# A change to a kernel

A Trainium2 kernel in raw Bass for eight cores. Each change is traced through the code before it is run; then its result is given, and at the end why.

## The inputs

From the reference program:

~~~python
kernel_name = 'mk_prb_d1_jaxref_1024_a4d800'
def setup_inputs(seed: int = 0):
    np.random.seed(seed)
    _w = jnp.asarray
    def _L0_attn_setup():
        import jax, jax.numpy as jnp
        import numpy as np
        B, S, H = (2, 8192, 1024)
        NUM_HEADS = 16
        HEAD_DIM = H // NUM_HEADS
        KERNEL = 7
        DILATION = 1
        SCALE = 1.0 / np.sqrt(HEAD_DIM)
        key = jax.random.key(seed)
        ks = jax.random.split(key, 9)
        init = 0.02
        return {'hidden_states': jax.random.normal(ks[0], (B, S, H), dtype=jnp.float32), 'w_q': jax.random.normal(ks[1], (H, H), dtype=jnp.float32) * init, 'b_q': jnp.zeros((H,), dtype=jnp.float32), 'w_k': jax.random.normal(ks[2], (H, H), dtype=jnp.float32) * init, 'b_k': jnp.zeros((H,), dtype=jnp.float32), 'w_v': jax.random.normal(ks[3], (H, H), dtype=jnp.float32) * init, 'b_v': jnp.zeros((H,), dtype=jnp.float32), 'w_o': jax.random.normal(ks[4], (H, H), dtype=jnp.float32) * init, 'b_o': jnp.zeros((H,), dtype=jnp.float32)}
    _L0_attn_in = _L0_attn_setup()
    def _L0_ffn_setup():
        import jax, jax.numpy as jnp
        import numpy as np
        EPS = 1e-05
        @jax.custom_vjp
        def ste_quantize(w):
            scale = jnp.maximum(jnp.mean(jnp.abs(w)), EPS)
            return jnp.clip(jnp.round(w / scale), -1.0, 1.0)
        def _ste_fwd(w):
            return (ste_quantize(w), None)
        def _ste_bwd(_, g):
            return (g,)
        ste_quantize.defvjp(_ste_fwd, _ste_bwd)
        key = jax.random.key(seed)
        k1, k2 = jax.random.split(key)
        x = jax.random.normal(k1, (8, 8192, 1024), dtype=jnp.float32)
        weight = jax.random.normal(k2, (1024, 1024), dtype=jnp.float32) * 0.02
        return {'x': x, 'weight': weight}
    _L0_ffn_in = _L0_ffn_setup()
    _d = {
        "L0_attn_hidden_states": _L0_attn_in["hidden_states"],
        "L0_attn_w_q": _L0_attn_in["w_q"],
        "L0_attn_b_q": _L0_attn_in["b_q"],
        "L0_attn_w_k": _L0_attn_in["w_k"],
        "L0_attn_b_k": _L0_attn_in["b_k"],
        "L0_attn_w_v": _L0_attn_in["w_v"],
        "L0_attn_b_v": _L0_attn_in["b_v"],
        "L0_attn_w_o": _L0_attn_in["w_o"],
        "L0_attn_b_o": _L0_attn_in["b_o"],
        "L0_ffn_weight": _L0_ffn_in["weight"],
    }
    _x0 = _d["L0_attn_hidden_states"]
    _d["L0_attn_hidden_states"] = jax.random.normal(jax.random.fold_in(jax.random.key(seed), 1), (2, 16384, 1024), dtype=_x0.dtype)
    del _x0
    return _d
~~~

## The kernel

This version passes the check below.

~~~python
import contextlib
import ml_dtypes
import numpy as np
import concourse.bass as bass
import concourse.mybir as mybir
from concourse.bass_utils import run_bass_kernel_spmd
F32 = mybir.dt.float32
BF16 = mybir.dt.bfloat16
AF = mybir.ActivationFunctionType
ALU = mybir.AluOpType
AX = mybir.AxisListType
H = 1024
NC = 8
OWN = 4096
TQ = 122
KW = 128
NW = 34
BW = 4
NB = 9
NT = OWN // 128
NXT = 33
ROWS = 128 * NXT
RING = 1536
XW = 2048
XEND = 1968
AR = 384
NEG = -1.0e30
TQB = BW * TQ
KB = 496
K1 = 4
def n_q(b):
    return min(TQB, OWN - TQB * b)
def n_k(b):
    return n_q(b) + 6
def last_tile(b):
    return (TQB * b + n_k(b) - 1) // 128
def last_window(t):
    return (128 * t + 127) // TQ
def out_step(t):
    return last_window(t) + 1
def out_tile(s):
    return next((t for t in range(NT) if out_step(t) == s), None)
def half(w, hf):
    return 2 * w + hf + 1
def qk_of(s):
    b, j = divmod(s + 5, BW)
    return (b, 2 * j) if 2 <= b < NB else None
def x_tile(s):
    return s + 9 if s + 9 < NXT else None
def build_program():
    nc = bass.Bass("TRN2", target_bir_lowering=False)
    x_h = nc.dram_tensor("x", [ROWS, H], F32, kind="ExternalInput").ap()
    w_h = {n: nc.dram_tensor(n, [H, H], F32, kind="ExternalInput").ap() for n in ("wq", "wk", "wo", "wft")}
    w_h["wv"] = nc.dram_tensor("wv", [256, 4 * H], F32, kind="ExternalInput").ap()
    bias_h = nc.dram_tensor("bias", [128, 24], F32, kind="ExternalInput").ap()
    bo_h = nc.dram_tensor("bo", [128, H], F32, kind="ExternalInput").ap()
    id_h = nc.dram_tensor("idm", [128, 128], BF16, kind="ExternalInput").ap()
    mk_h = nc.dram_tensor("mk", [128, 3 * KW], F32, kind="ExternalInput").ap()
    out_h = nc.dram_tensor("out", [OWN, H], F32, kind="ExternalOutput").ap()
    NR = 2
    with contextlib.ExitStack() as st:
        def sb(name, cols, dt):
            return st.enter_context(nc.sbuf_tensor(name, [128, cols], dt))
        def ps(name, cols):
            return st.enter_context(nc.psum_tensor(name, [128, cols], F32))
        def sem(name):
            return st.enter_context(nc.semaphore("s_" + name))
        w_b = {n: sb(n + "_b", 8 * H, BF16) for n in ("wq", "wk", "wv", "wo", "wft")}
        xnt = sb("xnt", 8 * XW, BF16)
        qt = [sb(f"qt{k}", 8 * TQB, BF16) for k in range(2)]
        kt = [sb(f"kt{k}", 8 * KB, BF16) for k in range(2)]
        v_sb = [sb(f"v{k}", H, BF16) for k in range(2)]
        x_sb = [sb(f"x{k}", H, F32) for k in range(3)]
        xn = [sb(f"xn{k}", H, BF16) for k in range(2)]
        sm = [sb(f"sm{k}", 8 * KW, F32) for k in range(2)]
        en = [sb(f"en{k}", 8 * KW, BF16) for k in range(2)]
        et = [[sb(f"et{k}{hf}", 8 * KW, BF16) for hf in range(2)] for k in range(2)]
        att = sb("att", 8 * AR, BF16)
        xr = [sb(f"xr{k}", H, F32) for k in range(NR)]
        brow = sb("brow", H, F32)
        neg = [sb(f"neg{k}", H, BF16) for k in range(2)]
        idm = sb("idm_sb", 128, BF16)
        mk = sb("mk_sb", 3 * KW, F32)
        bias = sb("bias_sb", 24, F32)
        bq8 = sb("bq8", 8, F32)
        ones = sb("ones", 128, F32)
        cst = sb("cst", 2, F32)
        bst = [sb(f"bst{k}", 12, F32) for k in range(2)]
        mv = [sb(f"mv{k}", 4, F32) for k in range(2)]
        nmx = [sb(f"nmx{k}", 8, F32) for k in range(2)]
        den = [sb(f"den{k}", 8, F32) for k in range(2)]
        rec = [sb(f"rec{k}", 8, F32) for k in range(2)]
        wab = sb("wab", 16, F32)
        p_p, p_s, p_f, p_a = ps("p_p", 1536), ps("p_s", 1024), ps("p_f", 1024), ps("p_a", 512)
        p_t = p_f[:, :].bitcast(BF16)
        xnt_c = xnt[:, :].rearrange("p (c n) -> p c n", c=8, n=XW)
        wf32 = ([xnt_c[:, 2 * k:2 * k + 2, 1024:2048].bitcast(F32) for k in range(4)]
                + [att[:, 0:2 * H].bitcast(F32).rearrange("p (a n) -> p a n", a=2, n=512),
                   brow[:, :].rearrange("p (a n) -> p a n", a=2, n=512)]
                + [xr[k][:, :].rearrange("p (a n) -> p a n", a=2, n=512) for k in range(2)])
        x_mem = [x_sb[0], x_sb[1], x_sb[2], sm[0], sm[1]]
        x_slot = [i if i < 5 else i - 5 if i < 8 else (i - 8) % 3 for i in range(NXT)]
        x_use = [sum(x_slot[j] == x_slot[i] for j in range(i + 1)) for i in range(NXT)]
        x_prev = [max((j for j in range(i) if x_slot[j] == x_slot[i]), default=None) for i in range(NXT)]
        s_x = [sem(f"x{k}") for k in range(5)]
        s_xr = [sem(f"xr{k}") for k in range(NR)]
        s_st = [sem(f"st{k}") for k in range(NR)]
        s_wq = [sem(f"wq{c}") for c in range(8)]
        s_wk = [sem(f"wk{c}") for c in range(8)]
        s_wv = [sem(f"wv{c}") for c in range(4)]
        s_wo = [sem(f"wo{c}") for c in range(4)]
        s_wf = [sem(f"wf{k}") for k in range(8)]
        s_et = [[sem(f"et{k}{hf}") for hf in range(2)] for k in range(2)]
        s_xt = [sem(f"xt{k}") for k in range(2)]
        s_xd = [sem(f"xd{k}") for k in range(2)]
        s_idm, s_bias, s_mk, s_bo = sem("idm"), sem("bias"), sem("mk"), sem("bo")
        s_cst, s_bq8, s_en0 = sem("cst"), sem("bq8"), sem("en0")
        s_stat, s_mv, s_ln, s_rstd, s_xn = sem("stat"), sem("mv"), sem("ln"), sem("rstd"), sem("xn")
        s_txn, s_xnt = sem("txn"), sem("xnt")
        s_qj, s_kj, s_vj = sem("qj"), sem("kj"), sem("vj")
        s_qe, s_ke, s_ve = sem("qe"), sem("ke"), sem("ve")
        s_s, s_add, s_nmx, s_exp, s_rec, s_en = (sem("s"), sem("add"), sem("nmx"), sem("exp"),
                                                 sem("rec"), sem("en"))
        s_av, s_att, s_f, s_o, s_out, s_xrb = (sem("av"), sem("att"), sem("f"), sem("o"),
                                               sem("out"), sem("xrb"))
        s_wad, s_wsum, s_wtot, s_wsc, s_wthr = (sem("wad"), sem("wsum"), sem("wtot"),
                                                       sem("wsc"), sem("wthr"))
        s_wdn, s_tern, s_ka, s_half, s_last = (sem("wdn"), sem("tern"), sem("ka"), sem("half"), sem("last"))
        block = st.enter_context(nc.Block())
        def xcols(k, u, n):
            return xnt[:, k * XW + u % RING:k * XW + u % RING + n]
        def p_out(t):
            return p_f if t < NT - 1 else p_s
        def heads(t, n=TQ):
            return t[0:n, :].rearrange("p (h n) -> p h n", h=8, n=KW)
        def wrapped(i):
            return i >= RING // 128 and i % (RING // 128) < 4 and 128 * (i % 12) + RING < XEND
        def k_done(b, c):
            return (s_ka, 8 * b + c + 1) if b < 2 else (s_ke, 8 * (b - 2) + c + 1)
        def xt_done(i):
            return 16 * sum(j % 2 == i % 2 for j in range(8, i + 1))
        def xd_done(i):
            return 16 * sum(wrapped(j) and j % 2 == i % 2 for j in range(i + 1))
        order = [("q", n) for n in range(16)] + [("k", n) for n in range(8 + K1)] + [("v", 0), ("v", 1)]
        for s in range(NW):
            if qk_of(s):
                n = 8 * qk_of(s)[0] + qk_of(s)[1]
                order += [("q", n), ("k", n)]
            elif 8 + K1 + 2 * s < 16:
                order.append(("k", 8 + K1 + 2 * s))
            if s + 1 < NW:
                order.append(("v", 2 * s + 2))
            if qk_of(s):
                order += [("q", n + 1), ("k", n + 1)]
            elif 8 + K1 + 2 * s < 16:
                order.append(("k", 9 + K1 + 2 * s))
            if s + 1 < NW:
                order.append(("v", 2 * s + 3))
        q_bank, k_bank, v_bank = ({m: 512 * (n % 3) for n, (kind, m) in enumerate(order) if kind == of}
                                  for of in "qkv")
        @block.sync
        def _(e):
            def x_load(i):
                if x_prev[i] is not None:
                    e.wait_ge(s_xn, x_prev[i] + 1)
                e.dma_start(x_mem[x_slot[i]][:, :], x_h[128 * i:128 * i + 128, :]).then_inc(s_x[x_slot[i]], 16)
            def xr_load(t):
                if t >= NR:
                    e.wait_ge(s_st[t % NR], 16 * (t // NR))
                e.dma_start(xr[t % NR][:, :], x_h[128 * t + 3:128 * t + 131, :]).then_inc(s_xr[t % NR], 16)
            def xn_transpose(i):
                e.wait_ge(s_xn, i + 1)
                if i == 8:
                    e.wait_ge(s_tern, 4)
                if i >= 12:
                    e.wait_ge(s_f, i - 11)
                n = min(128, XEND - 128 * (i % 12) - RING) // 16 * 16
                e.dma_start_transpose(xnt_c[:, :, 128 * (i % 12):128 * (i % 12) + 128],
                                      xn[i % 2][:, :]).then_inc(s_xt[i % 2], 16)
                if wrapped(i):
                    e.dma_start_transpose(xnt_c[:, :, RING + 128 * (i % 12):RING + 128 * (i % 12) + n],
                                          xn[i % 2][0:n, :]).then_inc(s_xd[i % 2], 16)
            def e_transpose(w, hf):
                e.wait_ge(s_en, half(w, hf))
                if w >= 2:
                    e.wait_ge(s_av, half(w - 2, hf))
                e.dma_start_transpose(heads(et[w % 2][hf], 128), en[hf][:, :]).then_inc(s_et[w % 2][hf], 16)
            x_load(0)
            x_load(1)
            e.dma_start(idm[:, :], id_h[:, :]).then_inc(s_idm, 16)
            x_load(2)
            x_load(3)
            e.dma_start(bias[:, :], bias_h[:, :]).then_inc(s_bias, 16)
            x_load(4)
            x_load(5)
            x_load(6)
            x_load(7)
            e.wait_ge(s_wq[6], 16)
            for k in range(8):
                e.dma_start(wf32[k], w_h["wft"][128 * k:128 * k + 128, :].rearrange(
                    "p (a n) -> p a n", a=2, n=512)).then_inc(s_wf[k], 16)
            e.dma_start(mk[:, :], mk_h[:, :]).then_inc(s_mk, 16)
            e.wait_ge(s_wv[1], 16)
            x_load(8)
            x_load(9)
            e_transpose(0, 0)
            e_transpose(0, 1)
            xn_transpose(8)
            for s in range(NW):
                i, t = x_tile(s), out_tile(s)
                if i is not None and i + 1 < NXT:
                    x_load(i + 1)
                if s + 1 < NW:
                    e_transpose(s + 1, 0)
                    e_transpose(s + 1, 1)
                if s == 1:
                    e.wait_ge(s_tern, 6)
                    e.dma_start(brow[:, :], bo_h[:, :]).then_inc(s_bo, 16)
                    for k in range(NR):
                        e.wait_ge(s_tern, 7 + k)
                        xr_load(k)
                if t is not None and 1 <= t and t + 1 < NT:
                    xr_load(t + 1)
                if i is not None:
                    xn_transpose(i)
            e.wait_ge(s_half, 1)
            e.dma_start(out_h[128 * (NT - 1):, 0:512], xr[(NT - 1) % NR][:, 0:512]).then_inc(s_last, 16)
            e.wait_ge(s_half, 2)
            e.dma_start(out_h[128 * (NT - 1):, 512:1024], xr[(NT - 1) % NR][:, 512:1024]).then_inc(s_last, 16)
            for t in range(NT - 1 - NR, NT - 1):
                e.wait_ge(s_st[t % NR], 16 * (t // NR + 1))
            e.wait_ge(s_last, 32)
        @block.gpsimd
        def _(e):
            def store(t):
                e.wait_ge(s_out, t + 1)
                e.dma_start(out_h[128 * t:128 * t + 128, :], xr[t % NR][:, :]).then_inc(s_st[t % NR], 16)
            def xr_bias(t):
                e.wait_ge(s_xr[t % NR], 16 * (t // NR + 1))
                e.tensor_tensor(xr[t % NR][:, :], xr[t % NR][:, :], brow[:, :], ALU.add).then_inc(s_xrb, 1)
            e.wait_ge(s_x[2], 16)
            for c in range(8):
                e.dma_start(w_b["wq"][:, H * c:H * c + H], w_h["wq"][128 * c:128 * c + 128, :]).then_inc(s_wq[c], 16)
            e.wait_ge(s_wf[5], 16)
            for c in range(8):
                e.dma_start(w_b["wk"][:, H * c:H * c + H], w_h["wk"][128 * c:128 * c + 128, :]).then_inc(s_wk[c], 16)
            for n in range(4):
                j, a = divmod(n, 2)
                e.dma_start(w_b["wv"][:, 4096 * j + 2048 * a:4096 * j + 2048 * a + 2048],
                            w_h["wv"][128 * j:128 * j + 128, 2048 * a:2048 * a + 2048]).then_inc(s_wv[n], 16)
            for n in range(4):
                e.dma_start(w_b["wo"][:, 2 * n * H:2 * n * H + 2 * H].rearrange("p (c n) -> p c n", c=2, n=H),
                            w_h["wo"][256 * n:256 * n + 256, :].rearrange("(c p) n -> p c n", c=2, p=128)
                            ).then_inc(s_wo[n], 16)
            e.wait_ge(s_bo, 16)
            xr_bias(0)
            for t in range(NT - 1):
                xr_bias(t + 1)
                store(t)
        @block.tensor
        def _(e):
            evicted = []
            def next_bank(ev, count):
                n = len(evicted)
                if n >= 3:
                    e.wait_ge(*evicted[n - 3])
                evicted.append((ev, count))
                return 512 * (n % 3)
            def xn_by_pe(i):
                e.wait_ge(s_xn, i + 1)
                if i == 0:
                    e.wait_ge(s_idm, 16)
                if i >= 2:
                    e.wait_ge(s_xnt, i - 1)
                at = H * (i % 2)
                for c in range(8):
                    op = e.transpose(p_t[:, at + KW * c:at + KW * c + KW], xn[i % 2][:, 128 * c:128 * c + 128], idm[:, :])
                op.then_inc(s_txn, 1)
            def block_ready(b):
                r = last_tile(b)
                if r < 8:
                    e.wait_ge(s_xnt, r + 1)
                    return
                for i in (r - 1, r):
                    if i >= 8:
                        e.wait_ge(s_xt[i % 2], xt_done(i))
                    if xd_done(i):
                        e.wait_ge(s_xd[i % 2], xd_done(i))
            def q_job(b, c):
                bank = next_bank(s_qe, 8 * b + c + 1)
                if b == 0:
                    e.wait_ge(s_wq[c], 16)
                if c == 0:
                    block_ready(b)
                for k in range(8):
                    op = e.matmul(p_p[:, bank:bank + n_q(b)], w_b["wq"][:, c * H + 128 * k:c * H + 128 * k + 128],
                                  xcols(k, TQB * b + 3, n_q(b)), start=(k == 0), stop=(k == 7))
                op.then_inc(s_qj, 1)
            def k_job(b, c):
                bank = next_bank(*k_done(b, c))
                if b == 0:
                    e.wait_ge(s_wk[c], 16)
                for k in range(8):
                    op = e.matmul(p_p[:, bank:bank + n_k(b)], w_b["wk"][:, c * H + 128 * k:c * H + 128 * k + 128],
                                  xcols(k, TQB * b, n_k(b)), start=(k == 0), stop=(k == 7))
                op.then_inc(s_kj, 1)
            def v_job(w, j):
                bank = next_bank(s_ve, 2 * w + j + 1)
                if w == 0:
                    e.wait_ge(s_wv[2 * j], 16)
                    e.wait_ge(s_wv[2 * j + 1], 16)
                for k in range(8):
                    op = e.matmul(p_p[:, bank:bank + 512], xcols(k, TQ * w, KW),
                                  w_b["wv"][:, 4096 * j + 512 * k:4096 * j + 512 * k + 512],
                                  start=(k == 0), stop=(k == 7))
                op.then_inc(s_vj, 1)
            def scores(w, hf):
                b, a = divmod(w, BW)
                if a == 0:
                    e.wait_ge(s_qe, 8 * b + 4 * hf + 4)
                    e.wait_ge(*k_done(b, 4 * hf + 3))
                if w >= 1 or hf:
                    e.wait_ge(s_add, half(w, hf) - 1)
                for c in range(4 * hf, 4 * hf + 4):
                    for par in range(2):
                        col = 512 * par + KW * (c % 4)
                        rows = slice(64 * par, 64 * par + 64)
                        op = e.matmul(p_s[0:TQ, col:col + KW],
                                      qt[b % 2][rows, c * TQB + a * TQ:c * TQB + a * TQ + TQ],
                                      kt[b % 2][rows, c * KB + a * TQ:c * KB + a * TQ + KW],
                                      start=True, stop=True)
                op.then_inc(s_s, 1)
            def att_v(w, hf):
                e.wait_ge(s_et[w % 2][hf], 16 * (w // 2 + 1))
                e.wait_ge(s_ve, half(w, hf))
                if w >= 1 or hf:
                    e.wait_ge(s_att, half(w, hf) - 1)
                for c in range(4):
                    for par in range(2):
                        d = 128 * (4 * hf + c) + 64 * par
                        op = e.matmul(p_a[64 * par:64 * par + 64, TQ * c:TQ * c + TQ],
                                      v_sb[w % 2][:, d:d + 64],
                                      et[w % 2][hf][:, KW * (4 * par + c):KW * (4 * par + c) + TQ],
                                      start=True, stop=True)
                op.then_inc(s_av, 1)
            def f_proj(t):
                p = p_out(t)
                if t == 0:
                    e.wait_ge(s_tern, 8)
                elif t < NT - 1:
                    e.wait_ge(s_out, t)
                else:
                    e.wait_ge(s_add, half(NW - 1, 1))
                for k in range(8):
                    for j in range(2):
                        op = e.matmul(p[:, 512 * j:512 * j + 512], xcols(k, 128 * t + 3, 128),
                                      w_b["wft"][:, k * H + 512 * j:k * H + 512 * j + 512],
                                      start=(k == 0), stop=False)
                op.then_inc(s_f, 1)
            def o_half(t, j):
                if t == 0:
                    for n in range(4):
                        e.wait_ge(s_wo[n], 16)
                e.wait_ge(s_att, half(last_window(t), 1))
                for k in range(8):
                    op = e.matmul(p_out(t)[:, 512 * j:512 * j + 512],
                                  att[:, k * AR + 128 * t % AR:k * AR + 128 * t % AR + 128],
                                  w_b["wo"][:, k * H + 512 * j:k * H + 512 * j + 512],
                                  start=False, stop=(k == 7))
                op.then_inc(s_o, 1)
            for i in range(4):
                xn_by_pe(i)
            for c in range(8):
                q_job(0, c)
                if c >= 4:
                    xn_by_pe(c)
            for c in range(8):
                q_job(1, c)
            e.wait_ge(s_wsum, 1)
            e.matmul(p_f[:, 0:1], ones[:, :], wab[:, 8:9], start=True, stop=True).then_inc(s_wtot, 1)
            for c in range(4):
                k_job(0, c)
            scores(0, 0)
            for c in range(4, 8):
                k_job(0, c)
            scores(0, 1)
            for c in range(K1):
                k_job(1, c)
            scores(1, 0)
            v_job(0, 0)
            v_job(0, 1)
            for s in range(NW):
                t = out_tile(s)
                n = K1 + 2 * s
                att_v(s, 0)
                if s + 1 < NW:
                    scores(s + 1, 1)
                if qk_of(s):
                    b, c = qk_of(s)
                    q_job(b, c)
                    k_job(b, c)
                elif n < 8:
                    k_job(1, n)
                if s + 1 < NW:
                    v_job(s + 1, 0)
                if t is not None:
                    f_proj(t)
                att_v(s, 1)
                if s + 2 < NW:
                    scores(s + 2, 0)
                if qk_of(s):
                    q_job(b, c + 1)
                    k_job(b, c + 1)
                elif n < 8:
                    k_job(1, n + 1)
                if t is not None:
                    o_half(t, 0)
                    o_half(t, 1)
                if s + 1 < NW:
                    v_job(s + 1, 1)
            f_proj(NT - 1)
            o_half(NT - 1, 0)
            o_half(NT - 1, 1)
        @block.vector
        def _(e):
            def stats(i):
                xs, bs, m = x_mem[x_slot[i]], bst[i % 2], mv[i % 2]
                e.wait_ge(s_x[x_slot[i]], 16 * x_use[i])
                for k in range(2):
                    op = e.bn_stats(bs[:, 6 * k:6 * k + 6], xs[:, 512 * k:512 * k + 512])
                op.then_inc(s_stat, 1)
                e.wait_ge(s_stat, i + 1)
                if i >= 2:
                    e.wait_ge(s_xn, i - 1)
                e.bn_aggr(m[:, 0:2], bs[:, 0:12]).then_inc(s_mv, 1)
            def normalise(i):
                m = mv[i % 2]
                e.wait_ge(s_rstd, i + 1)
                if i >= 10:
                    e.wait_ge(s_xt[i % 2], xt_done(i - 2))
                    if xd_done(i - 2):
                        e.wait_ge(s_xd[i % 2], xd_done(i - 2))
                elif i >= 2:
                    e.wait_ge(s_txn, i - 1)
                e.tensor_scalar(xn[i % 2][:, :], x_mem[x_slot[i]][:, :], m[:, 0:1], m[:, 3:4],
                                ALU.subtract, ALU.mult).then_inc(s_xn, 1)
            def k_evict(b, c):
                n = 8 * b + c
                e.wait_ge(s_kj, n + 1)
                if c == 0:
                    e.wait_ge(s_s, half(BW * (b - 2) + BW - 1, 1))
                e.tensor_scalar(kt[b % 2][:, c * KB:c * KB + n_k(b)], p_p[:, k_bank[n]:k_bank[n] + n_k(b)],
                                bias[:, 8 + c:9 + c], None, ALU.add).then_inc(s_ke, 1)
            def mask_max(w, hf):
                mt = 0 if w == 0 else (2 if w == NW - 1 else 1)
                e.wait_ge(s_s, half(w, hf))
                if w == 0 and hf == 0:
                    e.wait_ge(s_mk, 16)
                    e.wait_ge(s_xn, 5)
                if w >= 1:
                    e.wait_ge(s_en, half(w - 1, hf))
                e.tensor_tensor(heads(sm[hf]), heads(p_s),
                                mk[0:TQ, KW * mt:KW * mt + KW][:, None, :].broadcast_to([TQ, 8, KW]),
                                ALU.add).then_inc(s_add, 1)
                e.wait_ge(s_add, half(w, hf))
                if w >= 1:
                    e.wait_ge(s_exp, half(w - 1, hf))
                e.tensor_reduce(nmx[hf][0:TQ, :], heads(sm[hf]), AX.X, ALU.max,
                                negate=True).then_inc(s_nmx, 1)
            def weights(w, hf):
                e.wait_ge(s_exp, half(w, hf))
                e.reciprocal(rec[hf][0:TQ, :], den[hf][0:TQ, :]).then_inc(s_rec, 1)
                e.wait_ge(s_rec, half(w, hf))
                if w >= 1:
                    e.wait_ge(s_et[(w - 1) % 2][hf], 16 * ((w - 1) // 2 + 1))
                else:
                    e.wait_ge(s_en0, 1)
                e.tensor_tensor(heads(en[hf]), heads(sm[hf]),
                                rec[hf][0:TQ, :][:, :, None].broadcast_to([TQ, 8, KW]),
                                ALU.mult).then_inc(s_en, 1)
            def att_evict(w, hf):
                first = TQ * w
                n = min(TQ, OWN - first)
                at = first % AR
                old = (first + n - 1 - AR) // 128
                e.wait_ge(s_av, half(w, hf))
                if old >= 0:
                    e.wait_ge(s_o, 2 * old + 2)
                to = att[:, :].rearrange("p (c n) -> p c n", c=8, n=AR)[:, 4 * hf:4 * hf + 4, :]
                of = p_a[:, 0:4 * TQ].rearrange("p (c n) -> p c n", c=4, n=TQ)
                bv = bias[:, 16 + 4 * hf:20 + 4 * hf][:, :, None]
                m = min(n, AR - at)
                op = e.tensor_tensor(to[:, :, at:at + m], of[:, :, 0:m], bv.broadcast_to([128, 4, m]), ALU.add)
                if m < n:
                    op = e.tensor_tensor(to[:, :, 0:n - m], of[:, :, m:n], bv.broadcast_to([128, 4, n - m]), ALU.add)
                op.then_inc(s_att, 1)
            def out_add(t):
                e.wait_ge(s_o, 2 * t + 2)
                e.wait_ge(s_xrb, t + 1)
                e.tensor_tensor(xr[t % NR][:, :], p_out(t)[:, :], xr[t % NR][:, :], ALU.add).then_inc(s_out, 1)
            def out_half(t, j):
                e.wait_ge(s_o, 2 * t + 1 + j)
                e.wait_ge(s_xrb, t + 1)
                e.tensor_tensor(xr[t % NR][:, 512 * j:512 * j + 512], p_out(t)[:, 512 * j:512 * j + 512],
                                xr[t % NR][:, 512 * j:512 * j + 512], ALU.add).then_inc(s_half, 1)
            def parts(t):
                return t.rearrange("p (a n) -> p a n", a=2, n=512)
            def signs(k):
                up, dn = parts(w_b["wft"][:, k * H:(k + 1) * H]), parts(neg[k % 2][:, :])
                if k >= 2:
                    e.wait_ge(s_tern, k - 1)
                e.tensor_scalar(up, wf32[k], wab[:, 10:11], wab[:, 9:10], ALU.is_gt, ALU.mult)
                e.tensor_scalar(dn, wf32[k], wab[:, 11:12], wab[:, 9:10], ALU.is_lt, ALU.mult).then_inc(s_wdn, 1)
            def ternary(k):
                up, dn = parts(w_b["wft"][:, k * H:(k + 1) * H]), parts(neg[k % 2][:, :])
                e.wait_ge(s_wdn, k + 1)
                e.tensor_tensor(up, up, dn, ALU.subtract).then_inc(s_tern, 1)
            def wf_abs(k):
                e.wait_ge(s_wf[k], 16)
                e.tensor_reduce(wab[:, k:k + 1], wf32[k], AX.XY, ALU.add,
                                apply_absolute_value=True).then_inc(s_wad, 1)
            e.memset(cst[:, 0:1], 1e-5)
            e.memset(cst[:, 1:2], -0.5).then_inc(s_cst, 1)
            e.memset(ones[:, :], 1.0)
            e.memset(en[0][:, :], 0.0)
            e.memset(en[1][:, :], 0.0).then_inc(s_en0, 1)
            stats(0)
            normalise(0)
            stats(1)
            stats(2)
            normalise(1)
            stats(3)
            normalise(2)
            normalise(3)
            e.wait_ge(s_bias, 16)
            e.tensor_scalar_mul(bq8[:, :], bias[:, 0:8], 0.125).then_inc(s_bq8, 1)
            for i in range(4, 8):
                stats(i)
                if i >= 5:
                    normalise(i - 1)
            normalise(7)
            for k in range(8):
                wf_abs(k)
            e.wait_ge(s_wad, 8)
            e.tensor_reduce(wab[:, 8:9], wab[:, 0:8], AX.X, ALU.add).then_inc(s_wsum, 1)
            e.wait_ge(s_wtot, 1)
            e.tensor_scalar(wab[:, 9:10], p_f[:, 0:1], 1.0 / (H * H), 1e-5, ALU.mult,
                            ALU.max).then_inc(s_wsc, 1)
            e.wait_ge(s_wsc, 1)
            e.tensor_scalar_mul(wab[:, 10:11], wab[:, 9:10], 0.5)
            e.tensor_scalar_mul(wab[:, 11:12], wab[:, 9:10], -0.5).then_inc(s_wthr, 1)
            e.wait_ge(s_wthr, 1)
            signs(0)
            signs(1)
            ternary(0)
            mask_max(0, 0)
            for k in range(2, 4):
                signs(k)
                ternary(k - 1)
            mask_max(0, 1)
            weights(0, 0)
            signs(4)
            ternary(3)
            mask_max(1, 0)
            ternary(4)
            stats(8)
            weights(0, 1)
            normalise(8)
            for s in range(NW):
                t, i = out_tile(s - 1), x_tile(s)
                if s + 1 < NW:
                    weights(s + 1, 0)
                    mask_max(s + 1, 1)
                if t is not None:
                    out_add(t)
                if qk_of(s):
                    b, c = qk_of(s)
                    k_evict(b, c)
                att_evict(s, 0)
                if s == 0:
                    signs(5)
                if s == 1:
                    ternary(6)
                    signs(7)
                if i is not None:
                    stats(i)
                if s + 1 < NW:
                    weights(s + 1, 1)
                if s + 2 < NW:
                    mask_max(s + 2, 0)
                if qk_of(s):
                    k_evict(b, c + 1)
                if s == 0:
                    ternary(5)
                    signs(6)
                if s == 1:
                    ternary(7)
                att_evict(s, 1)
                if i is not None:
                    normalise(i)
            out_add(NT - 2)
            out_half(NT - 1, 0)
            out_half(NT - 1, 1)
        @block.scalar
        def _(e):
            def root(i):
                m = mv[i % 2]
                if i == 0:
                    e.wait_ge(s_cst, 1)
                e.wait_ge(s_mv, i + 1)
                e.activation(m[:, 2:3], m[:, 1:2], AF.Ln, bias=cst[:, 0:1]).then_inc(s_ln, 1)
                e.wait_ge(s_ln, i + 1)
                e.activation(m[:, 3:4], m[:, 2:3], AF.Exp, scale=cst[:, 1:2]).then_inc(s_rstd, 1)
            def xnt_copy(i):
                e.wait_ge(s_txn, i + 1)
                e.copy(xnt_c[:, :, 128 * i:128 * i + 128], p_t[:, H * (i % 2):H * (i % 2) + H].rearrange(
                    "p (c n) -> p c n", c=8, n=KW)).then_inc(s_xnt, 1)
            def k_evict(b, c):
                n = 8 * b + c
                e.wait_ge(s_kj, n + 1)
                e.activation(kt[b][:, c * KB:c * KB + n_k(b)], p_p[:, k_bank[n]:k_bank[n] + n_k(b)],
                             AF.Identity, bias=bias[:, 8 + c:9 + c]).then_inc(s_ka, 1)
            def q_evict(b, c):
                n = 8 * b + c
                e.wait_ge(s_qj, n + 1)
                if n == 0:
                    e.wait_ge(s_bq8, 1)
                if b >= 2 and c == 0:
                    e.wait_ge(s_s, half(BW * (b - 2) + BW - 1, 1))
                e.activation(qt[b % 2][:, c * TQB:c * TQB + n_q(b)], p_p[:, q_bank[n]:q_bank[n] + n_q(b)],
                             AF.Identity, bias=bq8[:, c:c + 1], scale=0.125).then_inc(s_qe, 1)
            def v_evict(w, j):
                n = 2 * w + j
                e.wait_ge(s_vj, n + 1)
                if w >= 2:
                    e.wait_ge(s_av, half(w - 2, j))
                e.copy(v_sb[w % 2][:, 512 * j:512 * j + 512], p_p[:, v_bank[n]:v_bank[n] + 512]).then_inc(s_ve, 1)
            def exps(w, hf, of=range(8)):
                e.wait_ge(s_nmx, half(w, hf))
                if w >= 1:
                    e.wait_ge(s_rec, half(w - 1, hf))
                for h in of:
                    op = e.activation(sm[hf][0:TQ, KW * h:KW * h + KW], sm[hf][0:TQ, KW * h:KW * h + KW], AF.Exp,
                                      bias=nmx[hf][0:TQ, h:h + 1], accum_out=den[hf][0:TQ, h:h + 1])
                if 7 in of:
                    op.then_inc(s_exp, 1)
            for i in range(4):
                root(i)
                if i >= 1:
                    xnt_copy(i - 1)
            xnt_copy(3)
            for c in range(8):
                q_evict(0, c)
                if c < 4:
                    root(4 + c)
                else:
                    xnt_copy(c)
            for c in range(8):
                q_evict(1, c)
            for c in range(4):
                k_evict(0, c)
            exps(0, 0, range(2))
            k_evict(0, 4)
            exps(0, 0, range(2, 5))
            k_evict(0, 5)
            exps(0, 0, range(5, 8))
            k_evict(0, 6)
            k_evict(0, 7)
            for c in range(K1):
                exps(0, 1, range(2 * c, 2 * c + 2))
                k_evict(1, c)
            exps(1, 0, range(4))
            v_evict(0, 0)
            exps(1, 0, range(4, 8))
            v_evict(0, 1)
            root(8)
            for s in range(NW):
                i = x_tile(s)
                n = K1 + 2 * s
                if s + 1 < NW:
                    exps(s + 1, 1, range(2))
                if qk_of(s):
                    b, c = qk_of(s)
                    q_evict(b, c)
                elif n < 8:
                    k_evict(1, n)
                if s + 1 < NW:
                    exps(s + 1, 1, range(2, 8))
                    v_evict(s + 1, 0)
                if i is not None:
                    root(i)
                if s + 2 < NW:
                    exps(s + 2, 0, range(3))
                if qk_of(s):
                    q_evict(b, c + 1)
                elif n < 8:
                    k_evict(1, n + 1)
                if s + 2 < NW:
                    exps(s + 2, 0, range(3, 8))
                if s + 1 < NW:
                    v_evict(s + 1, 1)
    return nc
def make_masks(core):
    t = np.arange(128)[:, None]
    j = np.arange(KW)[None, :]
    band = (j >= t) & (j <= t + 6)
    m = np.stack([band, band, band])
    half = NC // 2
    if core % half == 0:
        m[0][:, :3] = False
    if core % half == half - 1:
        m[2][:, OWN + 3 - TQ * (NW - 1):] = False
    add = np.where(m, np.float32(0.0), np.float32(NEG)).astype(np.float32)
    return np.ascontiguousarray(add.transpose(1, 0, 2).reshape(128, 3 * KW))
def kernel(L0_attn_hidden_states, L0_attn_w_q, L0_attn_b_q, L0_attn_w_k, L0_attn_b_k,
           L0_attn_w_v, L0_attn_b_v, L0_attn_w_o, L0_attn_b_o, L0_ffn_weight):
    x = np.ascontiguousarray(np.asarray(L0_attn_hidden_states, dtype=np.float32).reshape(-1, H))
    n_tok = x.shape[0]
    assert n_tok == NC * OWN
    xp = np.concatenate([np.zeros((3, H), np.float32), x,
                         np.zeros((ROWS - OWN - 3, H), np.float32)], axis=0)
    def by_columns(w):
        w = np.asarray(w, np.float32).reshape(8, 128, 8, 128)
        return np.ascontiguousarray(w.transpose(2, 1, 0, 3).reshape(H, H))
    def by_halves(w):
        w = np.asarray(w, np.float32).reshape(8, 128, 2, 512)
        return np.ascontiguousarray(w.transpose(2, 1, 0, 3).reshape(256, 4 * H))
    def vec(b):
        return np.asarray(b, np.float32).reshape(8, 128).T
    shared = {
        "wq": by_columns(L0_attn_w_q),
        "wk": by_columns(L0_attn_w_k),
        "wv": by_halves(L0_attn_w_v),
        "wo": np.ascontiguousarray(L0_attn_w_o, dtype=np.float32),
        "wft": np.ascontiguousarray(np.asarray(L0_ffn_weight, np.float32).T),
        "bias": np.ascontiguousarray(np.concatenate(
            [vec(L0_attn_b_q), vec(L0_attn_b_k), vec(L0_attn_b_v)], axis=1)),
        "bo": np.ascontiguousarray(np.broadcast_to(
            np.asarray(L0_attn_b_o, np.float32).reshape(1, H), (128, H))),
    }
    nc = build_program()
    in_maps = []
    for c in range(NC):
        in_maps.append({**shared, "idm": np.eye(128).astype(ml_dtypes.bfloat16), "x": np.ascontiguousarray(xp[c * OWN:c * OWN + ROWS]),
                        "mk": make_masks(c)})
    res = run_bass_kernel_spmd(nc, in_maps, core_ids=list(range(NC)))
    out = np.concatenate([r["out"] for r in res.results], axis=0)
    return out.reshape(2, n_tok // 2, H).astype(np.float32)
~~~

## The check

Each version is built for the chip and then run in the instruction-level simulator with its race detector on. The run must end, and the outputs must be finite and agree with the reference within bounds. A version can fail by a data race, a semaphore race, a deadlock, NaN or inf, wrong values, a read of memory that it has not written, or a refusal by the build. The simulator fills memory that was never written with NaN and refuses most reads of bytes that still belong to an earlier tile.

## Change 1, to the kernel above

~~~diff
--- before.py
+++ after.py
@@ -27,7 +27,6 @@
 NEG = -1.0e30
 TQB = BW * TQ
 KB = 496
-K1 = 4
 def n_q(b):
     return min(TQB, OWN - TQB * b)
 def n_k(b):
@@ -43,10 +42,10 @@
 def half(w, hf):
     return 2 * w + hf + 1
 def qk_of(s):
-    b, j = divmod(s + 5, BW)
-    return (b, 2 * j) if 2 <= b < NB else None
+    b, j = divmod(s + 6, BW)
+    return (b, 2 * j) if 1 <= b < NB else None
 def x_tile(s):
-    return s + 9 if s + 9 < NXT else None
+    return s + 10 if s + 10 < NXT - 1 else (NXT - 1 if s == NXT - 10 else None)
 def build_program():
     nc = bass.Bass("TRN2", target_bir_lowering=False)
     x_h = nc.dram_tensor("x", [ROWS, H], F32, kind="ExternalInput").ap()
@@ -141,19 +140,18 @@
             return 16 * sum(j % 2 == i % 2 for j in range(8, i + 1))
         def xd_done(i):
             return 16 * sum(wrapped(j) and j % 2 == i % 2 for j in range(i + 1))
-        order = [("q", n) for n in range(16)] + [("k", n) for n in range(8 + K1)] + [("v", 0), ("v", 1)]
+        order = [(kind, n + m) for n in (0, 4) for kind in "qk" for m in range(4)]
+        order += [(kind, n) for n in range(8, 12) for kind in "qk"] + [("v", 0)]
         for s in range(NW):
             if qk_of(s):
                 n = 8 * qk_of(s)[0] + qk_of(s)[1]
                 order += [("q", n), ("k", n)]
-            elif 8 + K1 + 2 * s < 16:
-                order.append(("k", 8 + K1 + 2 * s))
+            if s == 0:
+                order.append(("v", 1))
             if s + 1 < NW:
                 order.append(("v", 2 * s + 2))
             if qk_of(s):
                 order += [("q", n + 1), ("k", n + 1)]
-            elif 8 + K1 + 2 * s < 16:
-                order.append(("k", 9 + K1 + 2 * s))
             if s + 1 < NW:
                 order.append(("v", 2 * s + 3))
         q_bank, k_bank, v_bank = ({m: 512 * (n % 3) for n, (kind, m) in enumerate(order) if kind == of}
@@ -195,24 +193,30 @@
             x_load(5)
             x_load(6)
             x_load(7)
-            e.wait_ge(s_wq[6], 16)
+            e.dma_start(mk[:, :], mk_h[:, :]).then_inc(s_mk, 16)
+            e.wait_ge(s_wv[0], 16)
             for k in range(8):
                 e.dma_start(wf32[k], w_h["wft"][128 * k:128 * k + 128, :].rearrange(
                     "p (a n) -> p a n", a=2, n=512)).then_inc(s_wf[k], 16)
-            e.dma_start(mk[:, :], mk_h[:, :]).then_inc(s_mk, 16)
-            e.wait_ge(s_wv[1], 16)
+            e_transpose(0, 0)
+            e_transpose(0, 1)
+            e_transpose(1, 0)
+            e.wait_ge(s_wv[2], 16)
             x_load(8)
             x_load(9)
-            e_transpose(0, 0)
-            e_transpose(0, 1)
+            x_load(10)
+            e_transpose(1, 1)
             xn_transpose(8)
+            e_transpose(2, 0)
+            xn_transpose(9)
             for s in range(NW):
                 i, t = x_tile(s), out_tile(s)
                 if i is not None and i + 1 < NXT:
                     x_load(i + 1)
-                if s + 1 < NW:
-                    e_transpose(s + 1, 0)
-                    e_transpose(s + 1, 1)
+                if s + 2 < NW:
+                    e_transpose(s + 2, 1)
+                if s + 3 < NW:
+                    e_transpose(s + 3, 0)
                 if s == 1:
                     e.wait_ge(s_tern, 6)
                     e.dma_start(brow[:, :], bo_h[:, :]).then_inc(s_bo, 16)
@@ -239,13 +243,15 @@
                 e.wait_ge(s_xr[t % NR], 16 * (t // NR + 1))
                 e.tensor_tensor(xr[t % NR][:, :], xr[t % NR][:, :], brow[:, :], ALU.add).then_inc(s_xrb, 1)
             e.wait_ge(s_x[2], 16)
-            for c in range(8):
-                e.dma_start(w_b["wq"][:, H * c:H * c + H], w_h["wq"][128 * c:128 * c + 128, :]).then_inc(s_wq[c], 16)
-            e.wait_ge(s_wf[5], 16)
-            for c in range(8):
-                e.dma_start(w_b["wk"][:, H * c:H * c + H], w_h["wk"][128 * c:128 * c + 128, :]).then_inc(s_wk[c], 16)
+            for n in (0, 4):
+                for c in range(n, n + 4):
+                    e.dma_start(w_b["wq"][:, H * c:H * c + H], w_h["wq"][128 * c:128 * c + 128, :]).then_inc(s_wq[c], 16)
+                for c in range(n, n + 4):
+                    e.dma_start(w_b["wk"][:, H * c:H * c + H], w_h["wk"][128 * c:128 * c + 128, :]).then_inc(s_wk[c], 16)
             for n in range(4):
                 j, a = divmod(n, 2)
+                if n == 2:
+                    e.wait_ge(s_wf[5], 16)
                 e.dma_start(w_b["wv"][:, 4096 * j + 2048 * a:4096 * j + 2048 * a + 2048],
                             w_h["wv"][128 * j:128 * j + 128, 2048 * a:2048 * a + 2048]).then_inc(s_wv[n], 16)
             for n in range(4):
@@ -370,49 +376,52 @@
                 op.then_inc(s_o, 1)
             for i in range(4):
                 xn_by_pe(i)
-            for c in range(8):
+            for c in range(4):
                 q_job(0, c)
-                if c >= 4:
-                    xn_by_pe(c)
-            for c in range(8):
-                q_job(1, c)
-            e.wait_ge(s_wsum, 1)
-            e.matmul(p_f[:, 0:1], ones[:, :], wab[:, 8:9], start=True, stop=True).then_inc(s_wtot, 1)
             for c in range(4):
                 k_job(0, c)
             scores(0, 0)
             for c in range(4, 8):
+                q_job(0, c)
+                xn_by_pe(c)
+            for c in range(4, 8):
                 k_job(0, c)
             scores(0, 1)
-            for c in range(K1):
-                k_job(1, c)
+            q_job(1, 0)
+            k_job(1, 0)
+            q_job(1, 1)
+            k_job(1, 1)
             scores(1, 0)
+            q_job(1, 2)
+            k_job(1, 2)
+            scores(1, 1)
+            q_job(1, 3)
+            k_job(1, 3)
             v_job(0, 0)
-            v_job(0, 1)
+            e.wait_ge(s_wsum, 1)
+            e.matmul(p_f[:, 0:1], ones[:, :], wab[:, 8:9], start=True, stop=True).then_inc(s_wtot, 1)
+            scores(2, 0)
             for s in range(NW):
                 t = out_tile(s)
-                n = K1 + 2 * s
                 att_v(s, 0)
-                if s + 1 < NW:
-                    scores(s + 1, 1)
+                if s + 2 < NW:
+                    scores(s + 2, 1)
                 if qk_of(s):
                     b, c = qk_of(s)
                     q_job(b, c)
                     k_job(b, c)
-                elif n < 8:
-                    k_job(1, n)
+                if s == 0:
+                    v_job(0, 1)
                 if s + 1 < NW:
                     v_job(s + 1, 0)
                 if t is not None:
                     f_proj(t)
                 att_v(s, 1)
-                if s + 2 < NW:
-                    scores(s + 2, 0)
+                if s + 3 < NW:
+                    scores(s + 3, 0)
                 if qk_of(s):
                     q_job(b, c + 1)
                     k_job(b, c + 1)
-                elif n < 8:
-                    k_job(1, n + 1)
                 if t is not None:
                     o_half(t, 0)
                     o_half(t, 1)
@@ -534,15 +543,31 @@
             normalise(3)
             e.wait_ge(s_bias, 16)
             e.tensor_scalar_mul(bq8[:, :], bias[:, 0:8], 0.125).then_inc(s_bq8, 1)
-            for i in range(4, 8):
-                stats(i)
-                if i >= 5:
-                    normalise(i - 1)
+            stats(4)
+            stats(5)
+            normalise(4)
+            mask_max(0, 0)
+            stats(6)
+            normalise(5)
+            stats(7)
+            normalise(6)
             normalise(7)
-            for k in range(8):
+            weights(0, 0)
+            mask_max(0, 1)
+            mask_max(1, 0)
+            wf_abs(0)
+            wf_abs(1)
+            weights(0, 1)
+            mask_max(1, 1)
+            for k in range(2, 5):
+                wf_abs(k)
+            weights(1, 0)
+            for k in range(5, 8):
                 wf_abs(k)
             e.wait_ge(s_wad, 8)
             e.tensor_reduce(wab[:, 8:9], wab[:, 0:8], AX.X, ALU.add).then_inc(s_wsum, 1)
+            weights(1, 1)
+            mask_max(2, 0)
             e.wait_ge(s_wtot, 1)
             e.tensor_scalar(wab[:, 9:10], p_f[:, 0:1], 1.0 / (H * H), 1e-5, ALU.mult,
                             ALU.max).then_inc(s_wsc, 1)
@@ -553,28 +578,25 @@
             signs(0)
             signs(1)
             ternary(0)
-            mask_max(0, 0)
+            weights(2, 0)
+            stats(8)
             for k in range(2, 4):
                 signs(k)
                 ternary(k - 1)
-            mask_max(0, 1)
-            weights(0, 0)
+            normalise(8)
+            stats(9)
             signs(4)
             ternary(3)
-            mask_max(1, 0)
             ternary(4)
-            stats(8)
-            weights(0, 1)
-            normalise(8)
+            normalise(9)
             for s in range(NW):
                 t, i = out_tile(s - 1), x_tile(s)
-                if s + 1 < NW:
-                    weights(s + 1, 0)
-                    mask_max(s + 1, 1)
+                if s + 2 < NW:
+                    mask_max(s + 2, 1)
                 if t is not None:
                     out_add(t)
-                if qk_of(s):
-                    b, c = qk_of(s)
+                b, c = qk_of(s) or (0, 0)
+                if b >= 2:
                     k_evict(b, c)
                 att_evict(s, 0)
                 if s == 0:
@@ -584,20 +606,22 @@
                     signs(7)
                 if i is not None:
                     stats(i)
-                if s + 1 < NW:
-                    weights(s + 1, 1)
                 if s + 2 < NW:
-                    mask_max(s + 2, 0)
-                if qk_of(s):
-                    k_evict(b, c + 1)
+                    weights(s + 2, 1)
+                if s + 3 < NW:
+                    mask_max(s + 3, 0)
                 if s == 0:
                     ternary(5)
                     signs(6)
                 if s == 1:
                     ternary(7)
+                if b >= 2:
+                    k_evict(b, c + 1)
                 att_evict(s, 1)
                 if i is not None:
                     normalise(i)
+                if s + 3 < NW:
+                    weights(s + 3, 0)
             out_add(NT - 2)
             out_half(NT - 1, 0)
             out_half(NT - 1, 1)
@@ -649,54 +673,61 @@
                 if i >= 1:
                     xnt_copy(i - 1)
             xnt_copy(3)
-            for c in range(8):
+            for c in range(4):
                 q_evict(0, c)
-                if c < 4:
-                    root(4 + c)
-                else:
-                    xnt_copy(c)
-            for c in range(8):
-                q_evict(1, c)
+                root(4 + c)
             for c in range(4):
                 k_evict(0, c)
-            exps(0, 0, range(2))
-            k_evict(0, 4)
-            exps(0, 0, range(2, 5))
-            k_evict(0, 5)
-            exps(0, 0, range(5, 8))
-            k_evict(0, 6)
-            k_evict(0, 7)
-            for c in range(K1):
-                exps(0, 1, range(2 * c, 2 * c + 2))
-                k_evict(1, c)
+            xnt_copy(4)
+            for c in range(4, 8):
+                q_evict(0, c)
+                exps(0, 0, range(2 * c - 8, 2 * c - 6))
+                if c < 7:
+                    xnt_copy(c + 1)
+            for c in range(4, 8):
+                k_evict(0, c)
+            exps(0, 1, range(4))
+            q_evict(1, 0)
+            k_evict(1, 0)
+            exps(0, 1, range(4, 8))
+            q_evict(1, 1)
+            k_evict(1, 1)
             exps(1, 0, range(4))
+            q_evict(1, 2)
+            k_evict(1, 2)
+            exps(1, 0, range(4, 8))
+            q_evict(1, 3)
+            k_evict(1, 3)
+            exps(1, 1)
             v_evict(0, 0)
-            exps(1, 0, range(4, 8))
-            v_evict(0, 1)
+            exps(2, 0)
             root(8)
+            root(9)
             for s in range(NW):
                 i = x_tile(s)
-                n = K1 + 2 * s
+                b, c = qk_of(s) or (0, 0)
+                if s + 2 < NW:
+                    exps(s + 2, 1, range(2))
+                if b:
+                    q_evict(b, c)
+                if b == 1:
+                    k_evict(b, c)
+                if s + 2 < NW:
+                    exps(s + 2, 1, range(2, 8))
+                if s == 0:
+                    v_evict(0, 1)
                 if s + 1 < NW:
-                    exps(s + 1, 1, range(2))
-                if qk_of(s):
-                    b, c = qk_of(s)
-                    q_evict(b, c)
-                elif n < 8:
-                    k_evict(1, n)
-                if s + 1 < NW:
-                    exps(s + 1, 1, range(2, 8))
                     v_evict(s + 1, 0)
                 if i is not None:
                     root(i)
-                if s + 2 < NW:
-                    exps(s + 2, 0, range(3))
-                if qk_of(s):
+                if s + 3 < NW:
+                    exps(s + 3, 0, range(3))
+                if b:
                     q_evict(b, c + 1)
-                elif n < 8:
-                    k_evict(1, n + 1)
-                if s + 2 < NW:
-                    exps(s + 2, 0, range(3, 8))
+                if b == 1:
+                    k_evict(b, c + 1)
+                if s + 3 < NW:
+                    exps(s + 3, 0, range(3, 8))
                 if s + 1 < NW:
                     v_evict(s + 1, 1)
     return nc
~~~

### Trace

1. Hunks in order.
 - `K1` is removed. `qk_of` shifts to `s + 6` with `1 <= b`. `x_tile` becomes s+10, with tile 32 at s=23.
 - `order` (the p_p bank map) interleaves q and k by fours.
 - Sync: mask load moved up, wft loads now behind `s_wv[0]`, transposes of `en` one step further ahead, `x_load(10)` and `xn_transpose(9)` in the prologue.
 - Gpsimd: wq/wk by fours, `s_wf[5]` wait moved before wv piece 2.
 - Tensor: k_job(0,0..3) and `scores(0, 0)` moved before q_job(0,4..7) and xn_by_pe(4..7); later scores one half further ahead; wtot matmul moved.
 - Vector: prologue reordered with `mask_max(0, 0)` between stats(5) and stats(6); the loop works one half ahead.
 - Scalar: prologue reordered, block 1 K still evicted on this engine, root(9) added.

2. `x_tile`: s=0 gives 10, s=21 gives 31, s=22 gives None, s=23 gives 32. Loads 8, 9, 10 come from the prologue, 11 at s=0, 32 at s=21. Every tile is loaded once. Tile 32 waits `s_f >= 21`, so f_proj(20); last_window(20) = 2687//122 = 22, so its step is 23. That is the reason for the skipped trip, and it agrees.

3. Does the bank map match the tensor queue? Queue: q00-03, k00-03, q04-07, k04-07, then q10,k10 up to q13,k13, v(0,0); at s=0: q14,k14, v(0,1), v(1,0), q15,k15, v(1,1). `order` lists q0-3,k0-3,q4-7,k4-7, pairs 8..11, v0, then q12,k12,v1,v2,q13,k13,v3. They match, and from s=1 on the forms are equal.

4. Are Q and K ready for scores at a block edge? scores(4,0) runs at s=1 and needs q and k of block 1 to c=3: prologue. scores(4,1) runs at s=2 and needs c=7, done at s=1 (`qk_of(1)` = (1,6)). Block 2 starts at s=2, needing tile 11; that tile is normalised at s=1 and its transpose is on sync at s=1. `q_evict(2,0)` overwrites qt[0] after `s_s >= half(3,1)` = 8; scores(3,1) is issued at s=1. Closed.

5. wft loads and wv: sync waits wv piece 0, which gpsimd issues before its wait on `s_wf[5]`; piece 2 follows that. No cycle. wft tiles 0..3 lie in xnt columns 1024..2047, and xn_transpose(8) still waits `s_tern >= 4`. Closed.

6. sm[0] also holds x tile 3, sm[1] x tile 4. mask_max(0,0) keeps `e.wait_ge(s_xn, 5)`, and normalise(4) precedes it on the vector engine. Closed for the overwrite.

7. Now the early prologue, where mask_max(0,0) sits much earlier than before. The vector order is
 `stats(4)`, `stats(5)`, `normalise(4)`, `mask_max(0, 0)`, `stats(6)`, `normalise(5)`, `stats(7)`.
 mask_max(0,0) first executes `e.wait_ge(s_s, half(w, hf))`, which is `s_s >= 1`. The only incrementer of s_s is `scores`; the first count is scores(0,0).

8. What does scores(0,0) wait for? With a = 0: `e.wait_ge(s_qe, 8 * b + 4 * hf + 4)` is `s_qe >= 4`, and `k_done(0, 3)` is `s_ka >= 4`. Both are made on the scalar engine: q_evict(0,0..3), then k_evict(0,0..3).

9. Scalar order up to there:
 `for c in range(4): q_evict(0, c); root(4 + c)`, then `for c in range(4): k_evict(0, c)`.
 By trips: c=0: q_evict(0,0) makes s_qe 1, root(4) waits `s_mv >= 5`. c=1: s_qe 2, root(5) waits `s_mv >= 6`. c=2: s_qe 3, root(6) waits `e.wait_ge(s_mv, i + 1)` = 7. c=3 would make s_qe 4 and run root(7), waiting for 8.

10. Can s_mv reach 7 by then? Only `e.bn_aggr(...).then_inc(s_mv, 1)` in `stats` raises it, once per call. Vector has called stats(0..5) before mask_max(0,0), so s_mv is 6. stats(6) is behind mask_max(0,0) in the same stream. The Trainium skill, on the architecture, gives each engine its own instruction stream, synchronised only through semaphores; on PSUM it calls the scalar and vector queues strict FIFO. Neither engine can step past its wait.

11. Is some earlier wait able to release it? Up to that point progress is sound: stats(5) waits `s_xn >= 4` (normalise(3)); root(4) and root(5) have s_mv 5 and 6; normalise(4) has s_rstd 5 and `s_txn >= 3`, from the first four transposes on tensor. So the vector engine does arrive at mask_max(0,0), with the scalar engine at root(6). On tensor, q_job(0,0..3) can run and the banks allow k_job(0,0..2): the third waits only for q_evict(0,3), so already k_job(0,2) may be held too (it is the seventh job and waits for the fourth). Nothing there raises s_s.

12. The cycle: root(6) on scalar waits for stats(6) on vector; stats(6) is behind mask_max(0,0), waiting for scores(0,0) on tensor; scores(0,0) waits for s_qe 4 and s_ka 4 on scalar, both behind root(6). In the earlier code all eight stats calls preceded mask_max(0,0), so the same scalar loop was safe. No DMA or gpsimd instruction increments s_s, s_mv, s_qe or s_ka. The cycle depends on no timing.

13. Remaining places, briefly. The order of halves stays (0,0),(0,1),(1,0),(1,1),(2,0) and then (s+2,1),(s+3,0) in scores, mask_max, exps and weights. e_transpose(4,0) at sync s=1 waits att_v(2,0), which tensor reaches at the start of s=2, before q_job(2,0) needs tile 11. stats(9) needs `s_xn >= 8`, satisfied. The wtot matmul into p_f comes after `s_xnt >= 8` from block_ready(1), so bank 0 of p_f is free. None of these gives an earlier fault.

14. Weighing: the one fault found is certain on every schedule and lies in the prologue, before any window is finished. No race, uninitialised read or illegal operand was found before it. The forecast is a hang, with scalar stopped at root(6), vector at mask_max(0,0), and tensor held before scores(0,0).

Verdict before the run: it deadlocks (chance of passing: 2 in 100).

### Result

The version deadlocked.

~~~text
DeadlockException: Deadlock detected!
simulate(): machine quiescent with 5 timeline(s) still parked — deadlock:
  Core 0: ACT waits for DVE, DVE waits for PE, PE waits for ACT.
  Core 0: ACT is stuck at I-6793 (EventSemaphore, just before kernel.py:635): s_mv (Sem157) is 6 and must be >= 7. DVE I-5253 (BNStatsAggregate, kernel.py:444) would add 1, but comes 11 instructions after I-5242, where DVE is stuck; 26 more instructions would add to it.
  Core 0: DVE is stuck at I-5242 (EventSemaphore, just before kernel.py:471): s_s (Sem169) is 0 and must be >= 1. PE I-756 (Matmult, kernel.py:334) would add 1, but comes 29 instructions after I-727, where PE is stuck; 67 more instructions would add to it.
  Core 0: PE is stuck at I-727 (EventSemaphore, just before kernel.py:310): s_qe (Sem166) is 3 and must be >= 4. ACT I-6798 (Activation, kernel.py:654) would add 1, but comes 5 instructions after I-6793, where ACT is stuck; 68 more instructions would add to it.
  Core 0: SP is stuck at I-69 (EventSemaphore, just before kernel.py:185): s_en (Sem174) is 0 and must be >= 1. DVE I-5273 (TensorTensor, kernel.py:487) would add 1, but comes 31 instructions after I-5242, where DVE is stuck; 67 more instructions would add to it.
  Core 0: PL is stuck at I-501 (EventSemaphore, just before kernel.py:244): s_bo (Sem152) is 0 and must be >= 16. SP I-111 (DMACopy, kernel.py:222) would add 16, but comes 42 instructions after I-69, where SP is stuck.
~~~

## Trying a fix

Step 12 already found this cycle. ACT I-6793 is root(6), with s_mv 6 of 7; DVE I-5242 is mask_max(0, 0), with s_s 0 of 1; PE I-727 is scores(0, 0), with s_qe 3 of 4. A repair must let ACT finish four Q and four K evictions before root(6).

~~~diff
--- before.py
+++ after.py
@@ -676,7 +676,10 @@
             for c in range(4):
                 q_evict(0, c)
-                root(4 + c)
+                if c < 2:
+                    root(4 + c)
             for c in range(4):
                 k_evict(0, c)
+            root(6)
+            root(7)
             xnt_copy(4)
             for c in range(4, 8):
~~~

With only root(4) and root(5) among the evictions, s_qe and s_ka both reach 4 and scores(0, 0) runs. DVE then passes mask_max(0, 0), reaches stats(6), normalise(5) and stats(7), and feeds root(6) and root(7); normalise(5) needs only s_rstd 6 and s_txn 4. Every root stays in order and precedes xnt_copy(4). The remaining risk is a fault in the reordered loop that this stop hid; recounting its waits found none. Chance of passing: 88 in 100.

The patched version passed the check.

The pass confirms that the cycle is gone and that the reordered loop runs through; it was not run on a chip. The patch cures the fault, giving up only the early `root(6)` and `root(7)`. "PE I-727 is scores(0, 0)" is false: it is the bank wait of `k_job(0, 2)`, 29 instructions before I-756. "A repair must let ACT finish" is too strong: `mask_max(0, 0)` behind `stats(7)` would also break the cycle.

## Why change 1 failed

The rule: each engine runs its own stream and cannot pass its own wait, so a count made behind that wait cannot help to release it. The code supplies the cycle; the Trainium skill's architecture page supplies the separate streams. Before the change, all eight `stats` calls preceded `mask_max(0, 0)`. A chip would hang too, since the waits are real semaphore waits (not run).

The trace in hindsight. The forecast before the run was right; steps 9, 10 and 12 decided it.

Step 1 is false on distances. "later scores one half further ahead": `scores(s + 1, 1)` became `scores(s + 2, 1)`, two halves. "the loop works one half ahead": `mask_max` also moved two. "one step further ahead": the `en` transposes went from `(s + 1, 0)` to `(s + 2, 1)`, three halves.

Step 11 is false at "the banks allow k_job(0,0..2)": only `k_job(0, 0)` and `k_job(0, 1)` pass. What it then calls "may be held" is certain, since `k_job(0, 2)` needs the bank that `q_evict(0, 3)` frees.

The deadlock left step 13's later places untested; the patched version runs through them in the simulator.

To carry over. When a change moves an engine's cross-engine wait earlier in its stream, list what that engine still has to produce behind it. Then check that no engine on the way to the awaited count, directly or through further engines, needs one of those counts first.
